# A change to a kernel

A Trainium2 kernel in raw Bass. Each change is traced through the code before it is run; then its result is given, and at the end why.

## The inputs

From the reference program:

~~~python
kernel_name = 'mk_decoder_preln_d2_seqx_r8_2b75ac'
~~~

The reference program's inputs, by name, type and shape:

~~~text
x: float32 [1, 1024, 128]
ctx_1024: float32 [1, 6404, 128]
L0_attn_Wq: float32 [128, 128]
L0_attn_bq: float32 [128]
L0_attn_Wk: float32 [128, 128]
L0_attn_bk: float32 [128]
L0_attn_Wv: float32 [128, 128]
L0_attn_bv: float32 [128]
L0_attn_Wfb: float32 [256, 128]
L0_attn_bfb: float32 [128]
L0_attn_Wo: float32 [128, 128]
L0_attn_bo: float32 [128]
L0_attn_g1: float32 [128]
L0_attn_b1: float32 [128]
L0_attn_g2: float32 [128]
L0_attn_b2: float32 [128]
L0_xattn_Wq: float32 [128, 128]
L0_xattn_bq: float32 [128]
L0_xattn_Wk: float32 [128, 128]
L0_xattn_bk: float32 [128]
L0_xattn_Wv: float32 [128, 128]
L0_xattn_bv: float32 [128]
L0_xattn_gamma: float32 [128]
L0_xattn_beta: float32 [128]
L0_ffn_w_freq_real: float32 [128, 128]
L0_ffn_w_freq_imag: float32 [128, 128]
L0_ffn_bias: float32 [128]
L1_attn_q_proj: float32 [128, 128]
L1_attn_k_proj: float32 [128, 128]
L1_attn_v_proj: float32 [128, 128]
L1_attn_o_proj: float32 [128, 128]
L1_xattn_W: float32 [128, 128]
L1_xattn_b: float32 [128]
L1_ffn_W1: float32 [8, 128, 512]
L1_ffn_b1: float32 [8, 512]
L1_ffn_W2: float32 [8, 512, 128]
L1_ffn_b2: float32 [8, 128]
L1_ffn_gate_W: float32 [128, 8]
L1_ffn_shared_W: float32 [128, 128]
L1_ffn_shared_b: float32 [128]
L1_ffn_gamma: float32 [128]
L1_ffn_beta: float32 [128]
~~~

## The kernel

This version passes the check below. Parts that the changes do not touch are left out, as marked.

~~~python
from contextlib import ExitStack
import concourse.bass as bass
from concourse import mybir
ALU = mybir.AluOpType
ACT = mybir.ActivationFunctionType
AX = mybir.AxisListType
F32 = mybir.dt.float32
F16 = mybir.dt.float16
BF16 = mybir.dt.bfloat16
P = 128
TOKENS = 1024
TT = TOKENS // P
HALF = 512
HT = HALF // P
# ... lines 15 to 17 left out
HEADS, HD = 16, 8
GROUPS = 4
HPG = HEADS // GROUPS
STRIP = 32
EXPERTS, HIDDEN = 8, 512
HC = HIDDEN // P
VROW = P + 2
QW = 256
QT = QW // P
QCHUNKS = TOKENS // QW
MASKED = -1.0e30
Q_LOW, K_LOW, MAX_ROWS = slice(16, 24), slice(8, 16), slice(24, 26)
# ... lines 30 to 35 left out
ROWS = ["L0_attn_bfb", "L0_attn_bo", "L0_xattn_bv", "L0_xattn_gamma", "L0_xattn_beta", "L0_ffn_bias",
        "L1_ffn_shared_b", "L1_ffn_gamma", "L1_ffn_beta"]
WSCALE = 64.0
def decoder_kernel(nc, a, out):
    with ExitStack() as ctx:
        def sb(name, shape, dt=F32):
            return ctx.enter_context(nc.sbuf_tensor(name, shape, dt))
        def sem(name):
            return ctx.enter_context(nc.semaphore(name))
        PS = ctx.enter_context(nc.psum_tensor("PS", [P, 8, HALF], F32))
        X = sb("X", [P, TT, P])
        XN = sb("XN", [P, TT, P])
        XT = sb("XT", [P, TOKENS])
        NAT = sb("NAT", [P, TT, P])
        BIG = sb("BIG", [P, (KT + 1) * HALF])
        CT = sb("CT", [P, 2, CTX], F16)
        CTH, CTL = CT[:, 0, :], CT[:, 1, :]
        IDH = sb("IDH", [P, P], F16)
        VT16 = sb("VT16", [TAIL, 2, P], F16)
        QH = sb("QH", [P, TOKENS], F16)
        QL = sb("QL", [P, TOKENS], F16)
        VN = sb("VN", [P, KT, VROW])
        VTAIL = sb("VTAIL", [TAIL, VROW])
        RM = sb("RM", [P, 2, HALF])
        RJ = sb("RJ", [P, QW])
        OT = sb("OT", [P, TOKENS])
# ... lines 62 to 73 left out
        W = {n: SQUARES[:, k, :] for k, n in enumerate(SQ)}
        COLUMNS = sb("COLUMNS", [P, len(COLS)])
        C = {n: COLUMNS[:, k:k + 1] for k, n in enumerate(COLS)}
        ROWS_ALL = sb("ROWS_ALL", [P, len(ROWS), P])
        R = {n: ROWS_ALL[:, k, :] for k, n in enumerate(ROWS)}
# ... lines 79 to 93 left out
        s_x, s_sq, s_late, s_vec, s_mask, s_ctx, s_out = (sem(n) for n in (
            "x_loaded", "early_squares_loaded", "late_squares_loaded", "vectors_loaded", "masks_loaded", "context_loaded",
            "out_stored"))
        s_const, s_rows = sem("constants_set"), sem("rows_loaded")
        s_stats, s_aggr, s_var, s_rstd, s_normed, s_turned, s_xt = (sem(n) for n in (
            "norm_stats", "norm_aggregated", "norm_variance", "norm_rstd", "norm_applied", "norm_turned", "norm_xt"))
        s_centred, s_gain_added = sem("norm_centred"), sem("norm_gain_added")
        s_ctx_turned, s_ctx_hi, s_ctx_lo, s_ctx_kept, s_idh = (sem(n) for n in (
            "context_turned", "context_high", "context_low", "context_kept", "fp16_identity"))
        calls = {"norm": 0}
        def norm_stage(src, dst, eps, scale=1.0, bias=0.0, turn=True, loaded=None, alongside=None,
                       with_pe=None, with_act=None, pool_after=None, gain=None, store=False):
# ... lines 106 to 109 left out
            if gain is not None:
                calls["gains"] += 1
            if turn:
                calls["turns"] += 1
            with nc.Block() as block:
                @block.vector
                def _(dve):
                    if loaded is not None:
                        dve.wait_ge(loaded, 16)
                    def statistics(h):
# ... lines 120 to 125 left out
                        own = slice(h * HT, (h + 1) * HT)
                        dve.tensor_scalar(VE[:, own], MV[:, own, 1], eps, None, ALU.add).then_inc(s_var, 1)
# ... lines 128 to 132 left out
                    def centre(h):
                        for t in range(h * HT, (h + 1) * HT):
                            dve.scalar_tensor_tensor(out=dst[:, t, :], in0=src[:, t, :], scalar=MV[:, t, 0:1], in1=gain,
                                                     op0=ALU.subtract, op1=ALU.mult).then_inc(s_centred, 1)
                    def gain_and_add(h):
                        dve.wait_ge(s_rstd, 2 * n + h + 1)
                        for t in range(h * HT, (h + 1) * HT):
                            dve.wait_ge(s_centred, gains * TT + t + 1)
                            dve.scalar_tensor_tensor(out=X[:, t, :], in0=dst[:, t, :], scalar=RS[:, t:t + 1],
                                                     in1=X[:, t, :], op0=ALU.mult, op1=ALU.add
# ... lines 143 to 145 left out
                    if gain is None:
# ... lines 147 to 154 left out
                def _(pool):
                    for h in range(2):
                        own = slice(h * HT, (h + 1) * HT)
                        pool.wait_ge(s_var, 2 * n + h + 1)
                        pool.tensor_tensor(RS[:, own], VE[:, own], NEGHALF[:, own], ALU.pow).then_inc(s_rstd, 1)
                    if pool_after is not None:
                        pool_after(pool)
                if alongside is not None:
                    block.sync(alongside)
                if store:
                    @block.sync
                    def _(sp):
                        to = out[0].rearrange("(t p) d -> p t d", p=P)
                        for h in range(2):
                            sp.wait_ge(s_gain_added, gains * TT + (h + 1) * HT)
                            own = slice(h * HT, (h + 1) * HT)
                            sp.dma_start(to[:, own, :], X[:, own, :]).then_inc(s_out, 16)
                        sp.wait_ge(s_out, 32)
                if not turn and with_pe is not None:
                    block.tensor(with_pe)
                    block.scalar(with_act)
                if turn:
# ... lines 177 to 185 left out
                    def _(act):
                        if with_act is not None:
                            with_act(act)
                        for h in range(2):
                            act.wait_ge(s_turned, turns * TT + (h + 1) * HT)
                            act.activation(XT[:, h * HALF:(h + 1) * HALF], PS[:, h, :], ACT.Identity,
# ... lines 192 to 195 left out
        with nc.Block() as block:
            @block.sync
            def _(sp):
                sp.dma_start(X[:, :, :], a["x"][0].rearrange("(t p) d -> p t d", p=P)).then_inc(s_x, 16)
# ... lines 200 to 211 left out
        def lot_of(b):
            if b == CTX_LOTS - 1:
                return VTAIL[:, 0:P], VT16[:, :, :], TAIL, slice(KT * P, CTX)
            tiles = slice(4 * b, min(4 * b + 4, KT))
            return CN[:, tiles, :], CN16[:, :, tiles, :], P, slice(tiles.start * P, tiles.stop * P)
# ... lines 217 to 230 left out
        def turn_lots(pe, lots):
            for b in lots:
                _, parts, rows, cols = lot_of(b)
# ... lines 234 to 236 left out
                for k in range(2):
                    for t in range((cols.stop - cols.start + P - 1) // P):
                        src = parts[:, k, t, :] if b < CTX_LOTS - 1 else parts[:, k, :]
                        mm = pe.transpose(turned_bank(b)[:, k, t * P:t * P + rows], src, IDH[0:rows, 0:rows])
                mm.then_inc(s_ctx_turned, 1)
# ... lines 242 to 250 left out
        def early_loads(sp):
# ... lines 252 to 256 left out
            sp.dma_start(ROWS_ALL[:, :, :].rearrange("p k d -> p (k d)"), a["rows"].partition_broadcast(P)
# ... lines 258 to 262 left out
        norm_stage(X, XN, 1e-5, turn=False, loaded=s_x, alongside=early_loads)
        norm_stage(XN, XN, 1e-6, scale=C["L0_attn_g1"][:, 0:1], bias=C["L0_attn_b1"][:, 0:1])
        PADW = TOKENS + 4
        CHUNKS = 3
        CW = (TOKENS + 2) // CHUNKS
        TW = CW // 3
# ... lines 269 to 271 left out
        PR = work(at, 3, TOKENS + 2)
        PV = work(at + 3 * (TOKENS + 2), 3, TOKENS + 2)
        at += 6 * (TOKENS + 2)
        LM = work(at, TOKENS + 2)
        LA = work(at + TOKENS + 2, TOKENS + 2)
        LRN = BIG[0:TW, 0:CHUNKS * 3 * HEADS].rearrange("p (c k h) -> p c k h", c=CHUNKS, h=HEADS)
        LRW = BIG[0:TW, 512:512 + CHUNKS * 3 * P].rearrange("p (c h d) -> p c h d", c=CHUNKS, d=HD)
        (s_lrw, s_lp, s_lq, s_pad, s_prod, s_lsc, s_lmx, s_lsub, s_lexp, s_lsum, s_lst, s_lrc, s_lex, s_lpv, s_lpa,
         s_la, s_lz, s_lzc) = (
            sem(n) for n in (
# ... lines 282 to 286 left out
        CENTRES = [slice(c * CW, (c + 1) * CW) for c in range(CHUNKS)]
        TURN_BANK = (6, 7, 1)
        SPREAD_BANK = (6, 7, 0)
# ... lines 290 to 294 left out
        with nc.Block() as block:
            @block.tensor
            def _(pe):
                for k, (i, h) in enumerate(HALVES):
                    w = ("L0_attn_Wq", "L0_attn_Wk", "L0_attn_Wv")[i]
                    pe.matmul(PS[:, k, :], W[w], XT[:, h * HALF:(h + 1) * HALF], start=True,
                              stop=True).then_inc(s_lp, 1)
                def scores(c):
# ... lines 303 to 305 left out
                    for j in range(3):
                        pe.wait_ge(s_prod, 3 * c + j + 1)
                        mm = pe.matmul(PS[:, 3 * (c % 2) + j, 0:CW], W["blocks"], PR[:, j, CENTRES[c]], start=True,
                                       stop=True)
                    mm.then_inc(s_lsc, 1)
                def turn_sums(c):
                    pe.wait_ge(s_lsum, 2 * c + 2)
                    for k in range(3):
                        mm = pe.matmul(PS[0:TW, TURN_BANK[c], k * HEADS:(k + 1) * HEADS],
                                       LM[:, c * CW + k * TW:c * CW + (k + 1) * TW], ident[:, 0:P:HD], start=True,
                                       stop=True)
                    mm.then_inc(s_lst, 1)
                def spread(c):
                    pe.wait_ge(s_lrw, c + 1)
                    for k in range(3):
                        mm = pe.matmul(PS[:, SPREAD_BANK[c], k * TW:(k + 1) * TW],
                                       LRW[:, c, k * HEADS:(k + 1) * HEADS, :].rearrange("p h d -> p (h d)"),
                                       ident[0:TW, 0:TW], start=True, stop=True)
                    mm.then_inc(s_lex, 1)
# ... lines 325 to 345 left out
            def _(act):
                act.activation(IDH[:, :], ident, ACT.Copy).then_inc(s_idh, 1)
                for k, (i, h) in enumerate(HALVES):
                    v, b = ((LQ, "L0_attn_bq"), (LK, "L0_attn_bk"), (LV, "L0_attn_bv"))[i]
                    act.wait_ge(s_lp, k + 1)
                    act.activation(v[:, 2 + h * HALF:2 + (h + 1) * HALF], PS[:, k, :], ACT.Identity,
# ... lines 352 to 359 left out
                for c in range(CHUNKS):
                    act.wait_ge(s_lrc, c + 1)
                    act.activation(LRW[:, c, :, :], LRN[:, c, :, :].rearrange("p k h -> p (k h)").unsqueeze(2)
                                   .broadcast_to([TW, 3 * HEADS, HD]), ACT.Copy).then_inc(s_lrw, 1)
# ... lines 364 to 379 left out
            def _(dve):
# ... lines 381 to 385 left out
                def shift(c):
# ... lines 387 to 389 left out
                    dve.tensor_reduce(LM[:, CENTRES[c]], s.rearrange("p j q -> p q j"), AX.X,
# ... lines 391 to 401 left out
                def invert(c):
                    dve.wait_ge(s_lst, c + 1)
                    dve.reciprocal(LRN[:, c, :, :], PS[0:TW, TURN_BANK[c], 0:3 * HEADS].rearrange(
                        "p (k h) -> p k h", h=HEADS)).then_inc(s_lrc, 1)
# ... lines 406 to 437 left out
                for h in range(2):
                    dve.wait_ge(s_lz, (h + 1) * HT)
                    dve.tensor_tensor(NAT[:, h * HT:(h + 1) * HT, :],
                                      PS[:, MIX_BANK[h], :].rearrange("p (t d) -> p t d", d=P),
                                      R["L0_attn_bfb"].unsqueeze(1).broadcast_to([P, HT, P]),
                                      ALU.add).then_inc(s_lzc, 1)
        s_fa, s_fac, s_fm, s_fmc = (sem(n) for n in ("mix_parts", "mix_parts_copied", "mix_matrix", "mix_matrix_copied"))
# ... lines 445 to 459 left out
        norm_stage(NAT, NAT, 1e-6, scale=C["L0_attn_g2"][:, 0:1], bias=C["L0_attn_b2"][:, 0:1], alongside=late_loads,
# ... lines 461 to 463 left out
        s_lin, s_linb, s_ling, s_linx = (sem(n) for n in (
            "linear_done", "linear_biased", "linear_gelu", "linear_added"))
        def linear_stage(weight, bias_row, gelu, meanwhile=None, lots=()):
# ... lines 467 to 470 left out
            with nc.Block() as block:
# ... lines 472 to 480 left out
                def _(dve):
                    for h in range(2):
                        dve.wait_ge(s_lin, n * TT + (h + 1) * HT)
                        dve.tensor_tensor(NAT[:, h * HT:(h + 1) * HT, :],
# ... lines 485 to 488 left out
                    for h in range(2):
# ... lines 490 to 493 left out
                        v = X[:, h * HT:(h + 1) * HT, :]
                        dve.tensor_tensor(v, v, NAT[:, h * HT:(h + 1) * HT, :], ALU.add).then_inc(s_linx, 1)
                if gelu:
                    @block.scalar
                    def _(act):
                        for h in range(2):
                            act.wait_ge(s_linb, 2 * n + h + 1)
                            v = NAT[:, h * HT:(h + 1) * HT, :]
                            act.activation(v, v, ACT.Gelu).then_inc(s_ling, 1)
        linear_stage(W["L0_attn_Wo"][:, :], R["L0_attn_bo"], True, lots=LOTS_TURNED[1])
        s_q, s_qs, s_qf, s_qh, s_ql, s_cb, s_cbs = (sem(n) for n in (
            "cross_q", "cross_q_biased", "cross_q_folded", "cross_q_high", "cross_q_low", "cross_key_bias",
            "cross_key_bias_kept"))
        s_sc, s_scc, s_ring, s_joined, s_mt, s_mr, s_dg, s_mb = (sem(n) for n in (
            "cross_scores", "cross_scores_copied", "score_bank_maximum_taken", "cross_max_joined", "cross_max_turned",
            "cross_max_rows", "cross_max_diagonal", "cross_max_spread"))
        s_sub, s_pr, s_pv, s_rl, s_fin = (sem(n) for n in (
            "cross_shifted", "cross_probs", "cross_values", "cross_sum_recip", "cross_chunk_finished"))
        s_ont, s_onk, s_on, s_of = (sem(n) for n in (
            "cross_out_turned", "cross_out_turned_kept", "cross_out", "cross_finished"))
        QF = work(KT * HALF - TOKENS, TOKENS)
        CB = sb("CB", [P, TT])
        EXPT, s_expt = sb("EXPT", [P, 1]), sem("exp_table")
        ROWSET = sb("ROWSET", [P, 3, HPG])
        ROWSUM = sb("ROWSUM", [P, 3])
        ROWKIND = sb("ROWKIND", [P, 3])
        s_rowset, s_rowkind = sem("head_row_sets"), sem("head_row_kinds")
        def head_row_kinds(dve):
            rows = ident.rearrange("p (i r) -> p i r", r=STRIP)
            for k, own in enumerate((Q_LOW, K_LOW, MAX_ROWS)):
                dve.tensor_reduce(ROWSET[:, k, :], rows[:, :, own], AX.X, ALU.add).then_inc(s_rowset, 1)
            dve.wait_ge(s_rowset, 3)
            dve.tensor_reduce(ROWSUM[:, :], ROWSET[:, :, :], AX.X, ALU.add).then_inc(s_rowset, 1)
# ... lines 527 to 531 left out
        def query_stage(w_query, query_bias, w_fold, key_bias, lots=()):
            n = xc["n"]
            with nc.Block() as block:
                @block.tensor
                def _(pe):
                    for h in range(2):
                        pe.matmul(PS[:, h, :], w_query, XT[:, h * HALF:(h + 1) * HALF], start=True,
                                  stop=True).then_inc(s_q, 1)
                    turn_lots(pe, lots)
                    for h in range(2):
                        pe.wait_ge(s_qs, 2 * n + h + 1)
                        pe.matmul(PS[:, 2 + h, :], w_fold, QF[:, h * HALF:(h + 1) * HALF], start=True,
                                  stop=True).then_inc(s_qf, 1)
                    for t in range(TT):
                        mm = pe.matmul(PS[:, 4, t:t + 1], QF[:, t * P:(t + 1) * P], key_bias, start=True, stop=True)
                    mm.then_inc(s_cb, 1)
                @block.scalar
                def _(act):
                    for h in range(2):
                        act.wait_ge(s_q, 2 * n + h + 1)
                        act.activation(QF[:, h * HALF:(h + 1) * HALF], PS[:, h, :], ACT.Identity,
                                       bias=query_bias).then_inc(s_qs, 1)
                    for h in range(2):
                        act.wait_ge(s_qf, 2 * n + h + 1)
                        act.activation(QH[:, h * HALF:(h + 1) * HALF], PS[:, 2 + h, :], ACT.Copy).then_inc(s_qh, 1)
                @block.vector
                def _(dve):
# ... lines 559 to 561 left out
                    for h in range(2):
                        dve.wait_ge(s_qh, 2 * n + h + 1)
                        dve.tensor_tensor(QL[:, h * HALF:(h + 1) * HALF], PS[:, 2 + h, :],
                                          QH[:, h * HALF:(h + 1) * HALF], ALU.subtract).then_inc(s_ql, 1)
# ... lines 566 to 568 left out
        MAX_BANK, OUT_BANK = (4, 5), (6, 7)
# ... lines 570 to 574 left out
        def attend(finish, meanwhile=None):
# ... lines 576 to 589 left out
            def slot(b):
                j = chunk(b)[1]
                at = (b % SLOTS) * HALF
# ... lines 593 to 596 left out
            with nc.Block() as block:
# ... lines 598 to 600 left out
                def _(pe):
                    def score(b):
                        c, j = chunk(b)
                        qs = slice(c * QW, (c + 1) * QW)
                        if item_of(b) - (base + n * QCHUNKS) >= SCORE_BANKS:
                            pe.wait_ge(s_ring, item_of(b) - SCORE_BANKS + 1)
                        for k in range(1 if j == BLOCKS - 1 else 2):
                            keys = slice((2 * j + k) * P, min((2 * j + k + 1) * P, CTX))
# ... lines 609 to 611 left out
                            mm = pe.matmul(o, CTL[:, keys], QH[:, qs], start=False, stop=True)
                        mm.then_inc(s_sc, 1)
                    def values(b):
# ... lines 615 to 618 left out
                        for k in range(1 if j == BLOCKS - 1 else 2):
                            v = VTAIL[:, 0:P + 1] if j == BLOCKS - 1 else VN[:, 2 * j + k, 0:P + 1]
                            for t in range(QT):
                                mm = pe.matmul(PS[:, OUT_BANK[c % 2], t * QW:t * QW + P + 1],
# ... lines 623 to 625 left out
                        mm.then_inc(s_pv, 1)
                    def turn_maxima(c):
                        pe.wait_ge(s_ring, turn_item(c) - SCORE_BANKS + 1)
                        pe.wait_ge(s_joined, n * QCHUNKS + c + 1)
                        for t in range(QT):
                            mm = pe.transpose(PS[:, bank_of(turn_item(c)), t * P:(t + 1) * P],
                                              RJ[:, t * P:(t + 1) * P], ident[:, :])
                        mm.then_inc(s_mt, 1)
# ... lines 634 to 666 left out
                def _(dve):
# ... lines 668 to 687 left out
                    def row_maxima(c):
                        done = n * QCHUNKS + c
                        dve.wait_ge(s_mt, done + 1)
                        dve.tensor_reduce(MX[:, :], PS[:, bank_of(turn_item(c)), 0:QW].rearrange(
                            "p (k q) -> p k q", q=P), AX.X, ALU.max).then_inc(s_ring, 1)
                        cb = CB[:, c * QT:(c + 1) * QT]
                        dve.wait_ge(s_ring, turn_item(c) + 1)
                        dve.tensor_tensor(MC[:, :], MX[:, :], cb, ALU.add).then_inc(s_mr, 1)
                        dve.wait_ge(s_mr, 3 * done + 2)
                        dve.tensor_tensor(MX[:, :], MC[:, :], cb, ALU.subtract).then_inc(s_mr, 1)
                    def diagonals(c):
                        done = n * QCHUNKS + c
                        dve.wait_ge(s_mr, 3 * done + 3)
                        if done >= 1:
                            dve.wait_ge(s_mb, done)
                        for t in range(QT):
                            dve.tensor_scalar(DG[:, t, :], ident[:, :], MX[:, t:t + 1], None,
                                              ALU.mult).then_inc(s_dg, 1)
                    def shift(b):
                        c, j = chunk(b)
                        if j == 0:
                            dve.wait_ge(s_mb, n * QCHUNKS + c + 1)
                        m = PS[0:rows_of(j), MAX_BANK[c % 2], 0:QW]
                        if j < BLOCKS - 1:
                            s2 = slot(b).rearrange("p (k q) -> p k q", q=QW)
                            dve.tensor_tensor(s2, s2, m.unsqueeze(1).broadcast_to([P, 2, QW]),
                                              ALU.subtract).then_inc(s_sub, 1)
                        else:
                            dve.tensor_tensor(slot(b), slot(b), m, ALU.subtract).then_inc(s_sub, 1)
                    def divide(c):
                        o = PS[:, OUT_BANK[c % 2], :].rearrange("p (t q) -> p t q", q=QW)
                        dve.wait_ge(s_pv, base + (c + 1) * BLOCKS)
                        dve.reciprocal(RL[:, c * QT:(c + 1) * QT], o[:, :, P]).then_inc(s_rl, 1)
                        dve.wait_ge(s_rl, n * QCHUNKS + c + 1)
                        for t in range(QT):
                            done = finish(dve, c * QT + t, o[:, t, 0:P])
                        done.then_inc(s_fin, 1)
                    for t in range(ALL + LAG + 1):
                        c, j = chunk(t)
                        if 1 <= t <= ALL:
                            maximum(t - 1)
                            if chunk(t)[1] == 0:
                                join_maxima(c - 1)
                        if 1 <= c <= QCHUNKS and j == TURN_AT:
                            row_maxima(c - 1)
                        if 1 <= c <= QCHUNKS and j == DIAGONALS_AT:
                            diagonals(c - 1)
                        if 0 <= t - LAG + 2 < ALL:
                            shift(t - LAG + 2)
                        if t >= LAG + BLOCKS and (t - LAG) % BLOCKS == 0:
                            divide((t - LAG) // BLOCKS - 1)
            xc["n"] += 1
        ON = OT[:, :].rearrange("p (t d) -> p t d", d=P)
        def keep_out(dve, t, o):
            return dve.tensor_scalar(ON[:, t, :], o, RL[:, t:t + 1], None, ALU.mult)
        def add_out(dve, t, o):
            return dve.scalar_tensor_tensor(out=X[:, t, :], in0=o, scalar=RL[:, t:t + 1], in1=X[:, t, :], op0=ALU.mult,
                                            op1=ALU.add)
        def value_stage(w_value, dst, add, meanwhile=None):
            with nc.Block() as block:
                if meanwhile is not None:
                    block.gpsimd(meanwhile)
                @block.tensor
                def _(pe):
                    for t in range(TT):
                        pe.transpose(PS[:, t // HT, (t % HT) * P:(t % HT + 1) * P], ON[:, t, :],
                                     ident[:, :]).then_inc(s_ont, 1)
                    for t in range(TT):
                        pe.wait_ge(s_onk, t // HT + 1)
                        pe.matmul(PS[:, 2 + t // HT, (t % HT) * P:(t % HT + 1) * P], XT[:, t * P:(t + 1) * P],
                                  w_value, start=True, stop=True).then_inc(s_on, 1)
                @block.scalar
                def _(act):
                    for h in range(2):
                        act.wait_ge(s_ont, (h + 1) * HT)
                        act.activation(XT[:, h * HALF:(h + 1) * HALF], PS[:, h, :], ACT.Copy).then_inc(s_onk, 1)
                @block.vector
                def _(dve):
                    for h in range(2):
                        dve.wait_ge(s_on, (h + 1) * HT)
                        own = slice(h * HT, (h + 1) * HT)
                        dve.tensor_tensor(dst[:, own, :], PS[:, 2 + h, :].rearrange("p (t d) -> p t d", d=P),
                                          add[:, own, :], ALU.add).then_inc(s_of, 1)
        def work16(at, *shape):
            v = BIG[:, at:at + shape[0] * shape[1] // 2].bitcast(F16)
# ... lines 773 to 778 stand in the diff
        AT3 = work(22528, GROUPS - 1, TOKENS)
        AT = [AT3[:, g, :] for g in range(GROUPS - 1)] + [OT[:, :]]
        LOTS = 2 * GROUPS
        MXC = sb("MXC", [P, LOTS, HT, HPG, 2])
# ... lines 783 to 788 stand in the diff
            pool.memset(HEAD_ROWS, 0.0).then_inc(s_cw0, 1)
            pool.wait_ge(s_cw0, 1)
            for k, name in enumerate(("wqc_t", "wkc_t")):
                to = HEAD_ROWS[:, k, :].rearrange("p (m a r) -> p m a r", a=2, r=STRIP)
                w = W[name].rearrange("p (a k m) -> p m a k", a=2, k=HD)
                for r in range(3):
                    pool.tensor_copy(to[:, :, :, r * HD:(r + 1) * HD], w).then_inc(s_cw, 1)
            pool.memset(MXP[:, :, :], 0.0).then_inc(s_cmz, 1)
        def ones_in_values(pool):
            pool.memset(VA, 0.0).then_inc(s_cv0, 1)
            pool.wait_ge(s_cv0, 1)
            pool.memset(VA[:, :, :, HD:HD + 1], 1.0).then_inc(s_cv0, 1)
        norm_stage(X, XN, 1e-5, with_pe=lambda pe: turn_lots(pe, LOTS_TURNED[2]),
                   with_act=lambda act: keep_lots(act, LOTS_TURNED[2]))
        def over_tokens(row):
            return row.unsqueeze(1).broadcast_to([P, TT, P])
        s_pb = sem("rows_added")
        def add_biases(pool):
            pool.tensor_tensor(XN[:, :, :], XN[:, :, :], over_tokens(R["L0_xattn_bv"]), ALU.add).then_inc(s_pb, 1)
            pool.tensor_tensor(X[:, :, :], X[:, :, :], over_tokens(R["L0_xattn_beta"]), ALU.add).then_inc(s_pb, 1)
            head_row_weights(pool)
        query_stage(W["L0_xattn_Wq"][:, :], C["L0_xattn_bq"][:, 0:1], W["xwk_t"][:, :], C["L0_xattn_bk"][:, 0:1],
# ... lines 811 to 818 stand in the diff
            "head_rows_projected", "head_rows_high", "head_rows_split", "causal_values_projected", "causal_values"))
        ROW_BANKS = 6
        UNITS = [(g, side, h) for g in range(GROUPS) for side in range(2) for h in range(2)]
        with nc.Block() as block:
            def unit(n):
                g, side, h = UNITS[n]
                return (QS, KS)[side][:, g, h * HALF:(h + 1) * HALF], PS[:, n % ROW_BANKS, :]
            @block.tensor
            def _(pe):
                pe.wait_ge(s_cw, 6)
                for n, (g, side, h) in enumerate(UNITS):
                    if n >= ROW_BANKS:
                        pe.wait_ge(s_cl, n - ROW_BANKS + 1)
                    pe.matmul(unit(n)[1], HEAD_ROWS[:, side, g * P:(g + 1) * P], XT[:, h * HALF:(h + 1) * HALF],
                              start=True, stop=True).then_inc(s_cp, 1)
                for t in range(TT):
                    pe.matmul(PS[:, 6 + t // HT, (t % HT) * P:(t % HT + 1) * P], XT[:, t * P:(t + 1) * P],
                              W["wvc_t"][:, :], start=True, stop=True).then_inc(s_cvp, 1)
            @block.scalar
            def _(act):
                act.wait_ge(s_rowkind, 3)
                for n, (g, side, h) in enumerate(UNITS):
                    rows, bank = unit(n)
                    act.wait_ge(s_cp, n + 1)
                    act.activation(rows, bank, ACT.Identity, bias=ROWKIND[:, 2:3] if side else 0.0).then_inc(s_ch, 1)
            @block.vector
            def _(dve):
                for n, (g, side, h) in enumerate(UNITS):
                    rows, bank = unit(n)
# ... lines 848 to 853 stand in the diff
                    dve.tensor_copy(VA[:, h * HT:(h + 1) * HT, :, 0:HD],
                                    PS[:, 6 + h, :].rearrange("p (t h d) -> p t h d", h=HEADS, d=HD)
                                    ).then_inc(s_cv, 1)
        s_c1, s_c1m, s_c1j, s_c1k, s_c1n = (sem(n) for n in (
            "causal_rows", "causal_rows_used", "causal_row_max_joined", "causal_max_rest", "causal_max_part"))
        s_c2, s_c2e, s_c2v, s_c2a = (sem(n) for n in ("causal_scores", "causal_probs", "causal_mixed", "causal_mix_kept"))
        SHORT_AT_END = 2
        LOT = ([(g, 0) for g in range(GROUPS - SHORT_AT_END)] + [(g, 1) for g in range(GROUPS)]
               + [(g, 0) for g in range(GROUPS - SHORT_AT_END, GROUPS)])
        TURN_AFTER = 6
        WHILE_TURNED = 10
        ITEMS, LAST_ROW = [], []
        for lot, (g, h) in enumerate(LOT):
            rows_of_lot = [("rows", lot, t, c, i) for t in range(h * HT, (h + 1) * HT) for c in range(h + 1)
                           for i in range(HPG)]
            if lot >= 1:
                rows_of_lot.insert(TURN_AFTER, ("turn", lot - 1))
            ITEMS += rows_of_lot
            LAST_ROW.append(len(ITEMS))
        ITEMS.append(("turn", LOTS - 1))
        STEPS2 = [(lot, k) for lot, (g, h) in enumerate(LOT) for k in range((h + 1) * HT)]
        N2 = len(STEPS2)
        START2 = [STEPS2.index((lot, 0)) for lot in range(LOTS)]
        END2 = START2[1:] + [N2]
        def columns(h, k):
            first = max(0, k * P - h * HALF)
            return first, HALF - first
        def row_width(t, c):
            return min(HALF, (t + 1) * P - c * HALF)
        def item_work(item):
            return 0 if item[0] == "turn" else row_width(item[2], item[3]) + 64
        def plan():
            turn_at = [ITEMS.index(("turn", lot)) + 1 for lot in range(LOTS)]
            ahead = turn_at[0] + WHILE_TURNED
            done, per_step = ahead, []
            for n in range(N2):
                quota = 0.0
                for lot in range(LOTS):
                    steps = START2[lot] - 2 - n
                    if turn_at[lot] > done:
                        need = sum(item_work(i) for i in ITEMS[done:turn_at[lot]])
                        mine = columns(LOT[STEPS2[n][0]][1], STEPS2[n][1])[1]
                        span = sum(columns(LOT[STEPS2[m][0]][1], STEPS2[m][1])[1] for m in range(n, n + max(steps, 1)))
                        quota = max(quota, need * mine / span)
                upto = done
                while upto < len(ITEMS) and quota > 0:
                    quota -= item_work(ITEMS[upto])
                    upto += 1
                if len(ITEMS) - upto == 1:
                    upto += 1
                per_step.append(range(done, upto))
                done = upto
            return ahead, per_step
        AHEAD, WITH_STEP = plan()
        BANK = [((4, 5, 7, 0, 1, 2, 3)[j % 7] if j < AHEAD else (4, 5, 7)[j % 3]) for j in range(len(ITEMS))]
        USER_BEFORE = [max([m for m in range(j) if BANK[m] == BANK[j]], default=None) for j in range(len(ITEMS))]
        with nc.Block() as block:
            @block.tensor
            def _(pe):
                def pass1(j):
                    item, b = ITEMS[j], BANK[j]
                    if USER_BEFORE[j] is not None:
                        pe.wait_ge(s_c1m, USER_BEFORE[j] + 1)
                    if item[0] == "turn":
                        pe.wait_ge(s_c1n, 2 * (item[1] + 1))
                        for t in range(HT):
                            mm = pe.matmul(PS[:, b, t * P:(t + 1) * P], MXP[:, t, :], IDH[:, :], start=True, stop=True)
                        mm.then_inc(s_c1, 1)
                        return
                    _, lot, t, c, i = item
                    g, width, diagonal = LOT[lot][0], row_width(t, c), c == t // HT
# ... lines 925 to 932 stand in the diff
                    g, h = LOT[lot]
                    first, width = columns(h, k)
                    diagonal = k * P >= h * HALF
                    if n >= 1:
                        pe.wait_ge(s_c2e, 2 * n + pair - 1)
                    b = 2 * pair
                    if diagonal:
                        for a in range(2):
# ... lines 941 to 949 stand in the diff
                    lot, k = STEPS2[n]
                    g, h = LOT[lot]
                    first, width = columns(h, k)
                    if k == 0 and lot >= 1:
                        pe.wait_ge(s_c2a, lot)
                    pe.wait_ge(s_c2e, 2 * (n + 1))
                    for i in range(HPG):
                        mm = pe.matmul(PS[STRIP * i:STRIP * (i + 1), 6, first:HALF], VA[:, k, g * HPG + i, :],
                                       PB[:, n % 3, i, 0:width], start=(k == 0),
                                       stop=(k == (h + 1) * HT - 1), skip_group_check=True)
                    mm.then_inc(s_c2v, 1)
                for j in range(AHEAD):
                    pass1(j)
                pe.wait_ge(s_c1m, AHEAD)
                for n in range(N2):
                    lot, k = STEPS2[n]
                    if k == 0:
                        pe.wait_ge(s_c1m, ITEMS.index(("turn", lot)) + 1)
                    mine = WITH_STEP[n]
                    scores(n, 0)
                    for j in mine[:len(mine) // 2]:
                        pass1(j)
                    scores(n, 1)
                    for j in mine[len(mine) // 2:]:
                        pass1(j)
                    if n >= 1:
                        values(n - 1)
                values(N2 - 1)
            @block.scalar
            def _(act):
                def keep(lot):
                    g, h = LOT[lot]
                    act.wait_ge(s_c2v, END2[lot])
                    act.activation(AT[g][:, h * HALF:(h + 1) * HALF], PS[:, 6, :], ACT.Copy).then_inc(s_c2a, 1)
                for n in range(N2):
                    lot, k = STEPS2[n]
                    first, width = columns(LOT[lot][1], k)
                    for pair in range(2):
                        act.wait_ge(s_c2, 2 * n + pair + 1)
                        if n >= 3:
                            act.wait_ge(s_c2v, n - 2)
                        act.activation(PB[:, n % 3, 2 * pair:2 * pair + 2, 0:width],
                                       PS[:, 2 * pair:2 * pair + 2, 0:width], ACT.Exp,
                                       scale=float(HD) ** -0.5).then_inc(s_c2e, 1)
                    if k == 0 and lot >= 1:
                        keep(lot - 1)
                keep(LOTS - 1)
            @block.vector
            def _(dve):
                def join(lot):
                    dve.wait_ge(s_c1m, LAST_ROW[lot])
                    if lot >= 1:
                        dve.wait_ge(s_c1k, 2 * lot)
                    dve.tensor_tensor(MXL[:, :, :], MXC[:, lot, :, :, 0], MXC[:, lot, :, :, 1],
                                      ALU.max).then_inc(s_c1j, 1)
                for j, item in enumerate(ITEMS):
                    for lot in range(LOTS):
                        if LOT[lot][1] == 1 and j == LAST_ROW[lot] + 1:
                            join(lot)
                    dve.wait_ge(s_c1, j + 1)
                    if item[0] == "turn":
                        g, h = LOT[item[1]]
                        own = QS[:, g, h * HALF:(h + 1) * HALF]
                        dve.tensor_tensor(own, PS[:, BANK[j], :], own, ALU.add).then_inc(s_c1m, 1)
                        continue
                    _, lot, t, c, i = item
                    dve.tensor_reduce(MXC[:, lot, t % HT, i:i + 1, c], PS[:, BANK[j], 0:row_width(t, c)], AX.X,
                                      ALU.max).then_inc(s_c1m, 1)
            @block.gpsimd
            def _(pool):
                for lot, (g, h) in enumerate(LOT):
                    parts = MXP[:, :, :].rearrange("p t (i r) -> p t i r", r=STRIP)
                    high, low = (parts[:, :, :, MAX_ROWS.start + k] for k in range(2))
                    pool.wait_ge(s_c1m, LAST_ROW[lot])
                    if h == 1:
                        pool.wait_ge(s_c1j, sum(x[1] for x in LOT[:lot + 1]))
                        maxima = MXL[:, :, :]
                    else:
                        maxima = MXC[:, lot, :, :, 0]
                    if lot >= 1:
                        pool.wait_ge(s_c1n, 2 * lot)
                    pool.tensor_scalar(MXN[:, :, :], maxima, -1.0 / MAX_UNIT, None, ALU.mult).then_inc(s_c1k, 1)
                    if lot >= 1:
                        pool.wait_ge(s_c1m, ITEMS.index(("turn", lot - 1)) + 1)
# ... lines 1034 to 1041 left out
        s_ct1, s_cr, s_ca, s_ct2, s_ca2, s_co, s_cx = (sem(n) for n in (
            "causal_turned", "causal_recip", "causal_divided", "causal_turned_back", "causal_turned_kept",
            "causal_out", "causal_added"))
        RN = sb("RN", [P, TT, HEADS])
        AN = work(16384, TT, P)
        ANT = work(17408, TOKENS)
        with nc.Block() as block:
            @block.tensor
            def _(pe):
                for t in range(TT):
                    if t >= 4:
                        pe.wait_ge(s_ca, t - 3)
                    for g in range(GROUPS):
                        mm = pe.transpose(PS[:, t % 4, g * P:(g + 1) * P], AT[g][:, t * P:(t + 1) * P], ident[:, :])
                    mm.then_inc(s_ct1, 1)
# ... lines 1057 to 1065 left out
            def _(act):
                for h in range(2):
                    act.wait_ge(s_ct2, (h + 1) * HT)
                    act.activation(ANT[:, h * HALF:(h + 1) * HALF], PS[:, 4 + h, :], ACT.Copy).then_inc(s_ca2, 1)
            @block.vector
            def _(dve):
                for t in range(TT):
                    src = PS[:, t % 4, :].rearrange("p (h s) -> p h s", s=STRIP)
# ... lines 1074 to 1076 left out
                    dve.tensor_tensor(AN[:, t, :].rearrange("p (h d) -> p h d", d=HD), src[:, :, 0:HD],
                                      RN[:, t, :].unsqueeze(2).broadcast_to([P, HEADS, HD]),
                                      ALU.mult).then_inc(s_ca, 1)
                for h in range(2):
                    dve.wait_ge(s_co, (h + 1) * HT)
                    v = X[:, h * HT:(h + 1) * HT, :]
                    dve.tensor_tensor(v, PS[:, 6 + h, :].rearrange("p (t d) -> p t d", d=P), v, ALU.add).then_inc(s_cx, 1)
        ACC = work(0, TT, P)
        HID = work(1024, 2, HC, HALF)
# ... lines 1086 to 1089 left out
        GW = work(7360, EXPERTS)
# ... lines 1091 to 1096 left out
        CMB = work(8704, TT, EXPERTS)
        CMT = work(8768, TOKENS)
        def half_words(at, n):
            return BIG[:, at:at + n // 2].bitcast(F16)
        XH, XL = half_words(9792, TOKENS), half_words(10304, TOKENS)
        WH, WL = (half_words(at, 4 * HIDDEN).rearrange("p (s w h) -> p s w h", s=2, w=2) for at in (10816, 11840))
        HH, HL = (half_words(at, 2 * HC * HALF).rearrange("p (h c q) -> p h c q", h=2, c=HC) for at in (12864, 14912))
        s_wa, s_wb, s_ws, s_wh, s_wl, s_xh, s_xl = (sem(n) for n in (
# ... lines 1105 to 1127 left out
        s_fs, s_sb, s_gw, s_b1, s_gl, s_gc, s_ge, s_ct, s_ctc, s_sg, s_b2 = (sem(n) for n in (
# ... lines 1129 to 1138 left out
        norm_stage(X, XN, 1e-5)
        query_stage(W["w1x_t"][:, :], C["L1_xattn_b"][:, 0:1], W["L1_xattn_W"][:, :], C["L1_xattn_b"][:, 0:1])
        attend(add_out)
        norm_stage(X, XN, 1e-5, alongside=load_gate_and_first)
        s_ai, s_bc, s_hd, s_h, s_hg, s_hh, s_hl, s_y, s_acc = (sem(n) for n in (
# ... lines 1144 to 1148 left out
        with nc.Block() as block:
# ... lines 1150 to 1156 left out
            def _(pool):
# ... lines 1158 to 1162 left out
                pool.tensor_tensor(X[:, :, :], X[:, :, :], over_tokens(R["L1_ffn_beta"]), ALU.add).then_inc(s_pb, 1)
# ... lines 1164 to 1167 left out
            def _(pe):
                def turn_combination():
                    pe.wait_ge(s_gc, 14)
                    for t in range(TT):
                        mm = pe.transpose(PS[0:EXPERTS, 6 + t // HT, (t % HT) * P:(t % HT + 1) * P], CMB[:, t, :],
                                          ident[:, :])
                    mm.then_inc(s_ct, 1)
                def mix_biases():
                    pe.wait_ge(s_ctc, 1)
                    for t in range(TT):
                        mm = pe.matmul(PS[:, 6 + t // HT, (t % HT) * P:(t % HT + 1) * P],
                                       CMT[0:EXPERTS, t * P:(t + 1) * P], B2[0:EXPERTS, :], start=True, stop=True)
                    mm.then_inc(s_b2, 1)
# ... lines 1181 to 1184 left out
                def hidden(i, k, first):
                    slot, h = k // 2, k % 2
                    half = slice(h * HALF, (h + 1) * HALF)
                    if h == 0:
                        pe.wait_ge(s_wl, i * 2 + slot + 1)
                    for c in range(HC):
                        if not (first and k == 0):
                            pe.wait_ge(s_hh, (i * UPP + k - 1) * HC + c + 1)
                        cols = slice(c * P, (c + 1) * P)
                        product(PS[:, c, :], WH[:, slot, 0, cols], WL[:, slot, 0, cols], XH[:, half], XL[:, half],
                                True, True).then_inc(s_h, 1)
                def output(i, k, early):
# ... lines 1197 to 1203 left out
                    for t in range(HT):
                        for c in range(HC):
                            cols, mine = slice(c * P, (c + 1) * P), slice(t * P, (t + 1) * P)
                            mm = product(PS[:, 4 + k % 2, mine], HH[:, h, c, mine], HL[:, h, c, mine],
                                         WH[:, slot, 1, cols], WL[:, slot, 1, cols], c == 0, c == HC - 1)
                        mm.then_inc(s_y, 1)
                def step(i, first):
                    for k in range(UPP):
                        hidden(i, k, first)
                        if first and k == 1:
                            turn_combination()
                        if k > 0:
                            output(i, k - 1, first and k - 1 < 2)
                        elif not first:
                            output(i - 1, UPP - 1, False)
                        if first and k == 1:
                            mix_biases()
                pe.wait_ge(s_gw, 48)
                for t in range(TT):
                    mm = pe.matmul(PS[:, 7, t * EXPERTS:(t + 1) * EXPERTS], XT[:, t * P:(t + 1) * P], GW,
                                   start=True, stop=True)
                mm.then_inc(s_gl, 1)
                for t in range(TT):
                    mm = pe.matmul(PS[:, 4 + t // HT, (t % HT) * P:(t % HT + 1) * P], XT[:, t * P:(t + 1) * P],
                                   W["L1_ffn_shared_W"][:, :], start=True, stop=True)
                mm.then_inc(s_gl, 1)
# ... lines 1230 to 1236 left out
            def _(act):
                def step(i, first):
                    for k in range(UPP):
# ... lines 1240 to 1244 left out
                        if not (first and k < 2):
# ... lines 1246 to 1254 left out
                for h in range(2):
                    half = slice(h * HALF, (h + 1) * HALF)
# ... lines 1257 to 1260 left out
                act.activation(NAT[:, :, :], NAT[:, :, :], ACT.Gelu).then_inc(s_sg, 1)
# ... lines 1262 to 1266 left out
            def _(dve):
                def across(v):
                    return v.unsqueeze(2).broadcast_to([P, TT, EXPERTS])
                for h in range(2):
                    half = slice(h * HALF, (h + 1) * HALF)
# ... lines 1272 to 1274 left out
                dve.tensor_reduce(S8, PS[:, 7, 0:TT * EXPERTS].rearrange("p (t e) -> p t e", e=EXPERTS), AX.X,
# ... lines 1276 to 1280 left out
                dve.tensor_tensor(NAT[:, :, :].rearrange("p (h t) d -> p h t d", h=2),
                                  PS[:, 4:6, :].rearrange("p h (t d) -> p h t d", d=P),
                                  R["L1_ffn_shared_b"][:, :].unsqueeze(1).unsqueeze(1).broadcast_to([P, 2, HT, P]),
                                  ALU.add).then_inc(s_sb, 1)
                dve.wait_ge(s_ge, 1)
                dve.tensor_reduce(S8, LG, AX.X, ALU.add).then_inc(s_gc, 1)
# ... lines 1287 to 1302 left out
                dve.tensor_reduce(RK, G1, AX.X, ALU.add).then_inc(s_gc, 1)
# ... lines 1304 to 1307 left out
                dve.tensor_reduce(S8, CMB, AX.X, ALU.add).then_inc(s_gc, 1)
# ... lines 1309 to 1317 left out
                def start_accumulator():
                    dve.wait_ge(s_sg, 1)
                    dve.wait_ge(s_b2, 1)
                    dve.scalar_tensor_tensor(out=ACC.rearrange("p t d -> p (t d)").rearrange("p (h q) -> p h q", h=2),
                                             in0=NAT[:, :, :].rearrange("p t d -> p (t d)").rearrange(
# ... lines 1323 to 1347 left out
                def step(i, first):
                    for k in range(UPP):
                        low(i, k)
                        if first and k == 0:
                            keep_turned()
                        if first and k == 1:
# ... lines 1354 to 1356 left out
                        elif not first:
# ... lines 1358 to 1362 left out
        norm_stage(ACC, NAT, 1e-5, turn=False, gain=R["L1_ffn_gamma"], store=True)
def kernel(**inputs):
# ... lines 1365 to 1372 left out
    for name, w in (("wqc_t", "L1_attn_q_proj"), ("wkc_t", "L1_attn_k_proj")):
        f[name] = f[w].reshape(HEADS // 2, 2, HD, P).transpose(1, 2, 0, 3).reshape(P, P).T
# ... lines 1375 to 1378 left out
    turn = 2.0 * np.pi * (np.outer(k, k) % P) / P
    f["ident"] = np.eye(P, dtype=np.float32)
    f["cos"] = np.cos(turn).astype(np.float32)
    f["sin"] = np.sin(turn).astype(np.float32)
    f["nsin"] = -f["sin"]
    f["blocks"] = np.kron(np.eye(HEADS), np.ones((HD, HD))).astype(np.float32)
# ... lines 1385 to 1390 left out
    f["rows"] = np.concatenate([f[n] for n in ROWS])
    e = np.arange(EXPERTS)
    f["lower"] = (e[None, :] < e[:, None]).astype(np.float32).reshape(-1)
    used = ("x", "ctx_1024", "squares", "bf_squares", "columns", "rows", "lower", "b1_cols", "L1_ffn_b2", "L1_ffn_gate_W",
# ... lines 1395 to 1401 left out
    out = nc.dram_tensor("out_0", (1, TOKENS, P), F32, kind="ExternalOutput").ap()
# ... lines 1403 to 1405 left out
~~~

## The check

Each version is built for the chip and then run in the instruction-level simulator with its race detector on. The run must end, and the outputs must be finite and agree with the reference within bounds. A version can fail by a data race, a semaphore race, a deadlock, NaN or inf, wrong values, a read of memory that it has not written, or a refusal by the build. The simulator fills memory that was never written with NaN and refuses most reads of bytes that still belong to an earlier tile. The race detector takes semaphore waits and drains, with what follows from them, as order. Queue order serves between TensorE's matmuls and transposes, except in the row-tile case below; on another engine it does not order a compute instruction's write after an earlier compute instruction's read, whatever the distance. It also counts as data races, when nothing orders them, two engines on one PSUM bank and 32-partition quadrant, reads included; two matmuls from different row tiles of one tiling mode into one bank and quadrant; and two Pool instructions in which different Q7 cores both read or both write the same 16 partitions, the cores being counted from each operand's start partition. A wait on an engine's compute instruction covers its earlier compute instructions. Most reads of SBUF or PSUM bytes last written under another tensor's name are refused, padding included.

## Change 1, to the kernel above

~~~diff
--- before.py
+++ after.py
@@ -773,6 +773,7 @@
             return v.rearrange("p (a b) -> p a b", b=shape[1])
         QS = work16(0, GROUPS, TOKENS)
         KS = work16(2048, GROUPS, TOKENS)
+        KZ = work16(4096, HEADS, TOKENS)
         VA = work(12288, TT, HEADS, STRIP)
         PB = work(16384, 3 * HPG, HALF).rearrange("p (s i) q -> p s i q", i=HPG)
         HEAD_ROWS = SQUARES[:, 1:9, :].rearrange("p (w g) d -> p w (g d)", w=2)
@@ -783,6 +784,10 @@
         MXN = sb("MXN", [P, HT, HPG])
         MXL = sb("MXL", [P, HT, HPG])
         MXP = sb("MXP", [P, HT, P], F16)
+        s_ck0, s_ckz = sem("head_keys_cleared"), sem("head_keys_apart")
+        def clear_keys(pool, k):
+            heads = slice(k * HEADS // 2, (k + 1) * HEADS // 2)
+            pool.memset(KZ[:, heads, :].bitcast(F32), 0.0).then_inc(s_ck0, 1)
         s_cv0, s_cw0, s_cw, s_cmz = (sem(n) for n in (
             "causal_v_set", "head_row_weights_cleared", "head_row_weights", "causal_max_parts_cleared"))
         def head_row_weights(pool):
@@ -811,8 +816,8 @@
                     lots=LOTS_TURNED[3])
         attend(keep_out, add_biases)
         value_stage(W["L0_xattn_Wv"], NAT, XN, meanwhile=ones_in_values)
-        norm_stage(NAT, NAT, 1e-5, turn=False, gain=R["L0_xattn_gamma"])
-        norm_stage(X, XN, 1e-5)
+        norm_stage(NAT, NAT, 1e-5, turn=False, gain=R["L0_xattn_gamma"], pool_after=lambda pool: clear_keys(pool, 0))
+        norm_stage(X, XN, 1e-5, pool_after=lambda pool: clear_keys(pool, 1))
         linear_stage(MIX[:, :], R["L0_ffn_bias"], False)
         norm_stage(X, XN, 1e-5)
         s_cp, s_ch, s_cl, s_cvp, s_cv = (sem(n) for n in (
@@ -848,6 +853,12 @@
                     dve.wait_ge(s_ch, n + 1)
                     dve.scalar_tensor_tensor(out=rows, in0=rows, scalar=ROWKIND[:, side:side + 1], in1=bank,
                                              op0=ALU.mult, op1=ALU.add).then_inc(s_cl, 1)
+                    if (side, h) == (1, 1):
+                        dve.wait_ge(s_ck0, 2)
+                        dve.wait_ge(s_cl, n + 1)
+                        for i in range(HPG):
+                            own = slice(STRIP * i, STRIP * (i + 1))
+                            dve.tensor_copy(KZ[own, g * HPG + i, :], KS[own, g, :]).then_inc(s_ckz, 1)
                 dve.wait_ge(s_cv0, 2)
                 for h in range(2):
                     dve.wait_ge(s_cvp, (h + 1) * HT)
@@ -925,8 +936,8 @@
                     if diagonal:
                         pe.matmul(PS[:, b, width - P:width], IDB[:, :], MASKN[:, :], start=True, stop=False,
                                   skip_group_check=True)
-                    pe.matmul(PS[:, b, 0:width], QS[STRIP * i:STRIP * (i + 1), g, t * P:(t + 1) * P],
-                              KS[STRIP * i:STRIP * (i + 1), g, c * HALF:c * HALF + width], start=not diagonal, stop=True,
+                    pe.matmul(PS[:, b, 0:width], QS[:, g, t * P:(t + 1) * P],
+                              KZ[:, g * HPG + i, c * HALF:c * HALF + width], start=not diagonal, stop=True,
                               skip_group_check=True).then_inc(s_c1, 1)
                 def scores(n, pair):
                     lot, k = STEPS2[n]
@@ -941,9 +952,8 @@
                             pe.matmul(PS[:, b + a, 0:P], IDB[:, :], MASKT[:, :], start=True, stop=False,
                                       skip_group_check=True)
                     for a in range(2):
-                        rows = slice(STRIP * (b + a), STRIP * (b + a + 1))
-                        mm = pe.matmul(PS[:, b + a, 0:width], KS[rows, g, k * P:(k + 1) * P],
-                                       QS[rows, g, h * HALF + first:(h + 1) * HALF],
+                        mm = pe.matmul(PS[:, b + a, 0:width], KZ[:, g * HPG + 2 * pair + a, k * P:(k + 1) * P],
+                                       QS[:, g, h * HALF + first:(h + 1) * HALF],
                                        start=not diagonal, stop=True, skip_group_check=True)
                     mm.then_inc(s_c2, 1)
                 def values(n):
~~~

### Trace

1. The diff, in order.
 - `KZ = work16(4096, HEADS, TOKENS)`: a new fp16 view of `BIG`, [P, 16, 1024].
 - Semaphores `s_ck0` and `s_ckz`, and `clear_keys`: a Pool memset of half of `KZ` viewed as fp32.
 - The gain norm and the norm after it each receive a `pool_after`, for k = 0 and k = 1.
 - In the projection block, DVE copies strips of `KS` into `KZ` after each unit with (side, h) = (1, 1).
 - `pass1`: the operands become `QS[:, g, ...]` and `KZ[:, g * HPG + i, ...]`, with K = 128 instead of 32.
 - `scores`: `KZ[:, g * HPG + 2 * pair + a, ...]` and full `QS`; the local `rows` is gone. Banks and semaphore increments are as before.

2. Extents in `BIG`, in fp32 words. `work16` takes `shape[0] * shape[1] // 2` words.
 - `QS` is 4*1024/2 = 2048 words, 0..2048. `KS` is 2048..4096.
 - `KZ` is 16*1024/2 = 8192 words, 4096..12288.
 - `VA` starts at 12288 and takes 8*16*32 = 4096, to 16384. `PB` takes 12*512 = 6144, to 22528. `AT3` takes 3072, to 25600.
 `KZ` fills the gap exactly and touches no neighbour. It adds no SBUF, since `AT3` already reaches 25600.

3. Does another user still hold words 4096..12288 when the memsets run? The score slots of `attend` lie in `BIG`, and `QF` lies near its end; both belong to blocks finished before. `ones_in_values` already writes `VA` in `BIG` during `value_stage`, just after `attend`, on the strength of the block boundary. The first clear comes one block later still. The blocks between it and the projection are two norms, the mixing linear stage and another norm, and their printed operands include `X`, `XN`, `XT`, `NAT`, `PS` and `MIX`. Where `MIX`, `IDB`, `MASKN` and `MASKT` are allocated is left out. No printed line puts any of them in this range, and `attend` has run over part of `BIG` before all of them are used. The printed lines give no overlap.

4. The memset. k = 0 gives heads 0..8, and k = 1 gives `1 * 16 // 2` = 8 to 16. Each slice is contiguous, [P, 8, 1024] fp16, so `.bitcast(F32)` gives [P, 8, 512], starting at word 4096 or 8192 and thus aligned. Fp32 zero is fp16 zero twice. The operand is SBUF, legal for Pool. Both clears start at partition 0 and cover disjoint words, so no two Q7 cores meet on the same bytes. Together they cover all 16 heads.

5. Are the hooks called? `norm_stage` has `pool_after` as a parameter and its Pool body ends with `if pool_after is not None: pool_after(pool)`. That body is not conditional on `turn` or `gain` in the printed lines. The Pool waits are on `s_var`, which `statistics` increments per half whatever the gain, so the memset is reached. `s_ck0` becomes 1, then 2. Nothing else increments it.

6. DVE in the projection block. `UNITS` runs g, then side, then h, so (side, h) = (1, 1) falls at n = 3, 7, 11, 15.
 - n = 3: `dve.wait_ge(s_ck0, 2)` passes, since both clears belong to earlier blocks. `dve.wait_ge(s_cl, 4)` waits for DVE's own four writes, units 2 and 3 being `KS[:, 0, 0:512]` and `KS[:, 0, 512:1024]`.
 - The four copies read `KS[own, 0, :]` for partitions 0..32, 32..64, 64..96, 96..128, and write heads 0..3.
 - n = 7: `s_cl` at 8, heads 4..7. n = 15: `s_cl` at 16, heads 12..15.
 The Trainium skill (VectorE page) says the drain does not make a same-engine read after write safe. The explicit `s_cl` wait supplies that order. ACT may meanwhile write the next g's `QS` or `KS` rows, which the copies do not read. Each ACT write of `KS[:, g]` precedes the corresponding `s_cl` increment through `s_ch`.

7. Could the extra waits deadlock? PE waits for `s_cl` at n - 5; DVE reaches 4 before the first new wait. At n = 3 the `s_cl` wait needs only increments DVE has already issued. There is no cycle. The copies have one SBUF input each, with input and output on the same start quadrant, and the shapes are [32, 1024] on both sides.

8. Who orders the copies before PE reads `KZ`? `s_ckz` is never waited on. Does that leave a race? The reads lie in the next `nc.Block()`. Neither the printed `pass1` and `scores` nor the printed `values` waits for `s_cl` or `s_cv`, yet PE reads DVE's `QS` and `VA` there. The order is therefore the end of the block, and the new copies stand before the `VA` copies on the same DVE stream: a join covering the latter also covers the former.

9. Arithmetic of `pass1`. Previously head i of group g contracted strip i only. Now the sum covers 128 rows, and `KZ[:, g * HPG + i, :]` is nonzero only on partitions 32i..32i+31. The other 96 rows add QS * 0. Is QS finite there? ACT writes all 128 partitions of `QS` from a projection whose weights were zeroed by `pool.memset(HEAD_ROWS, 0.0)` and then filled, and DVE processes them all. Rows 26..31 are zero and the maximum rows hold finite values. The added terms are exact zeros. The copied strip includes `K_LOW` and the maximum rows of `KS`, so the fp16 split and maximum subtraction survive.
 First item: lot 0, t = 0, c = 0, i = 0: lhsT [128, 128], rhs [128, 128], output `PS[:, 4, 0:128]`. Last width: t = 7, c = 1 gives 512, one bank.

10. `scores`. `b = 2 * pair`, so the old strip number b + a equals 2 * pair + a, the new head offset. For lot (0, 0), pair 1, a = 1: head 3, bank 3, as before. The last group with pair 1, a = 1 gives head 15, in bounds. `KZ[..., k * P:(k + 1) * P]` is lhsT [128, 128]; rhs is `QS` from h*512 + first to (h+1)*512, of `width` columns. `rows` has no other use in the printed function.

11. Does full-height `QS` meet a DVE write? A turn item writes `QS[:, g, h half]` on all partitions, after `dve.wait_ge(s_c1, j + 1)`. PE's earlier row items for that lot are covered by that wait. Later row items belong to other (g, h) and so to other columns. `scores` for that lot follows `pe.wait_ge(s_c1m, ITEMS.index(("turn", lot)) + 1)`. The widening to 128 partitions brings in only rows the same turn writes together.

12. Accumulation and banks. The mask matmul `IDB` with `start=True` and the score matmul with `start=not diagonal` share a bank as before, now both with K = 128. The Trainium skill (PSUM page) warns about two row tiles writing one bank together; the full-height operands have one row position, so the change removes that hazard. PE dtypes stay fp16 on both sides.

13. After the causal block, `BIG` is reused by the following stages (`AN` at 16384, then FFN views and the second `attend`), all in later blocks. `KZ` is read only in the causal block.

14. Weighing. The riskiest new access is DVE's strip copy into memory cleared by Pool and out of `KS` just written by DVE; `dve.wait_ge(s_ck0, 2)` and `dve.wait_ge(s_cl, n + 1)` close it. The PE read is closed by the block boundary that already carries `QS` and `VA`. What remains open is only the placement of names on left-out lines. The forecast is a pass.

Verdict before the run: it passes the check (chance of passing: 88 in 100).

### Result

The version passed the check. It also gave the right result on a Trainium2 chip.

## Why change 1 passed

A near version failed with a data race:

~~~text
RaceCondition: Single-core race (core 0)
READ(BIG) without proper synchronization with prior op WRITE(BIG) which is DVE instruction #504, but this READ is only synchronized with DVE instructions through #503.
[cut]
~~~

From that version to this one:

~~~diff
--- before.py
+++ after.py
@@ -856,5 +856,5 @@
                     if (side, h) == (1, 1):
                         dve.wait_ge(s_ck0, 2)
-                        dve.wait_ge(s_cl, n - 1)
+                        dve.wait_ge(s_cl, n + 1)
                         for i in range(HPG):
                             own = slice(STRIP * i, STRIP * (i + 1))
~~~

The easiest place to break is DVE's strip copy: `dve.tensor_copy(KZ[own, g * HPG + i, :], KS[own, g, :])` reads both halves of `KS[:, g]`, just written by the same engine. Those halves are units n - 1 and n, because the copy runs at (side, h) = (1, 1). Their `scalar_tensor_tensor` instructions bring `s_cl` to n and n + 1, so only `dve.wait_ge(s_cl, n + 1)` covers both.

The near version waited for n - 1. At n = 3 that is 2, which covers units 0 and 1 and leaves units 2 and 3, the two halves of `KS[:, 0]`, unordered. The message fits: a read of `BIG` synchronized through DVE #503 while #504 wrote it. Likely #503 is unit 1, #504 is unit 2 and the reader is the first strip copy; the message does not name them.

The Trainium skill's VectorE page says that the DRAIN after every DVE op does not make a same-engine read after write safe, and the deciding rule is the check's: only semaphore waits and explicit drains, with what follows from them, order a DVE read after an earlier DVE instruction's write. The message shows the checker applying it.

The other risks close in code. `dve.wait_ge(s_ck0, 2)` follows both clears, PE reads `KZ` only in the next block, and the zero strips add exact zeros to finite `QS` rows.

The trace in hindsight. The forecast was right. Step 6 decided it: units n = 3, 7, 11, 15, with `s_cl` at n + 1 covering both halves of `KS`.

Step 12 is false in "so the change removes that hazard". The old code had none to remove: `scores` always put strip b + a into bank b + a, and `pass1` put one strip matmul into a bank between waits on `s_c1m`. The mask matmul is full height, not another row tile of the strips' tiling mode.

Step 3 rested on left-out placements of `MIX`, `IDB`, `MASKN` and `MASKT`. The pass settles that doubt for the checker, and the right result on the chip agrees. Step 9's finite `QS` rows also lean on the left-out end of `ROWKIND`'s setup.

To carry over. When a DVE copy is added behind same-engine writes of its source, count which increment each source part gives, and check that the wait reaches the last of them, not merely an earlier unit.
